# A change to a kernel

A Trainium2 kernel in Tile for eight cores. Each change is traced through the code before it is run; then its result is given, and at the end why.

## The inputs

The reference program's inputs, by name, type and shape, before any split over the cores:

~~~text
x: bfloat16 [128, 64, 128]
ctx_1024: bfloat16 [128, 64, 128]
L0_attn_Wq: bfloat16 [128, 1024]
L0_attn_bq: bfloat16 [1024]
L0_attn_Wk: bfloat16 [128, 1024]
L0_attn_bk: bfloat16 [1024]
L0_attn_Wv: bfloat16 [128, 1024]
L0_attn_bv: bfloat16 [1024]
L0_attn_Wproj: bfloat16 [1024, 128]
L0_attn_bproj: bfloat16 [128]
L0_attn_wq_feat: bfloat16 [64, 32]
L0_attn_wk_feat: bfloat16 [64, 32]
L0_xattn_Wq: bfloat16 [128, 128]
L0_xattn_bq: bfloat16 [128]
L0_xattn_Wk: bfloat16 [128, 128]
L0_xattn_bk: bfloat16 [128]
L0_xattn_Wv: bfloat16 [128, 128]
L0_xattn_bv: bfloat16 [128]
L0_xattn_Wo: bfloat16 [128, 128]
L0_xattn_bo: bfloat16 [128]
L0_ffn_W_fc: bfloat16 [512, 128]
L0_ffn_ln_w: bfloat16 [512]
L0_ffn_ln_b: bfloat16 [512]
L0_ffn_W_proj: bfloat16 [128, 512]
~~~

## The kernel

This version passes the check below. Lines that stand in the diff are not repeated here, as marked.

~~~python
# ... lines 1 to 5 stand in the diff
ALU = mybir.AluOpType
AX = mybir.AxisListType
# ... lines 8 to 13 stand in the diff
    NOSYNC = mybir.DependencyInfo(mybir.DependencyClass.NoSync, mybir.DependencyReason.DATA)
    V, S, P, T = nc.vector, nc.scalar, nc.gpsimd, nc.tensor
    from contextlib import ExitStack
    with ExitStack() as st:
        cst = st.enter_context(tc.sbuf_pool(name="cst", bufs=1))
        big = st.enter_context(tc.sbuf_pool(name="big", bufs=1))
        hp = st.enter_context(tc.sbuf_pool(name="hp", bufs=2))
        up = st.enter_context(tc.sbuf_pool(name="up", bufs=4))
        psp = st.enter_context(tc.psum_pool(name="psp", bufs=8))
        chain = {}
        def ps(shape=(128, 512), dt=F32):
            return psp.tile(list(shape), dt, tag="ps", name="ps")
        def dep(a, b):
            tc.add_manual_dep(a, b.name, NOSYNC, reason="order")
        def mm(key, o, l, r, start=True, stop=True, chk=False):
            i = T.matmul(o, lhsT=l, rhs=r, start=start, stop=stop, skip_group_check=chk)
            i = i.ins
            if key is not None:
                k = id(key)
                if k in chain:
                    dep(i, chain[k][1])
                chain[k] = (key, i)
            return i
        def tr(o, i, idn):
            return T.transpose(o, i, idn)
        xin = ins["x"][:, :, :].rearrange("b s d -> (b s) d")
        cin = ins["ctx_1024"][:, :, :].rearrange("b s d -> (b s) d")
        x_nat = big.tile([128, 8, 128], BF, name="x_nat")
        c_nat = big.tile([128, 8, 128], BF, name="c_nat")
        wk_n = big.tile([128, 1024], BF, name="wk_n")
        wq_n = big.tile([128, 1024], BF, name="wq_n")
# ... lines 45 to 64 stand in the diff
                          ("L0_attn_bproj", R_BP, 1), ("L0_xattn_bq", R_XQ, 1), ("L0_xattn_bk", R_XK, 1),
# ... lines 66 to 102 stand in the diff
        P.memset(BO[:], 0.0)
        L0 = cst.tile([128, 128], BF, name="L0")
        P.memset(L0[:], 0.0)
        P.memset(L0[0:1, :], 1.0)
        bvbd = cst.tile([128, 8, 4, 16], BF, name="bvbd")
        P.memset(bvbd[:], 0.0)
        onesc = cst.tile([128, 128], BF, name="onesc")
# ... lines 110 to 117 stand in the diff
            P.memset(r_[64:128, :], 1.0)
            RT.append(r_)
            m_ = cst.tile([128, 4, 8, 4], BF, name=f"mx{H}")
            P.memset(m_[:], 0.0)
            mx.append(m_)
        vaug = big.tile([128, 8, 16, 9], BF, name="vaug")
# ... lines 124 to 133 stand in the diff
        for nm, wn in (("k", wk_n), ("q", wq_n), ("v", wv_n)):
            p = trans8(lambda i: wn[:, 128 * i:128 * i + 128])
            w = big.tile([128, 8, 128], BF, name="wT" + nm)
            V.tensor_copy(out=w[:], in_=p[:])
            wT[nm] = w
            if nm == "k":
                p = trans8(lambda i: x_nat[:, i, :])
                V.tensor_copy(out=xT[:].rearrange("d (t p) -> d t p", t=8), in_=p[:])
        wkf = big.tile([128, 512], BF, name="wkf")
        wqf = big.tile([128, 512], BF, name="wqf")
# ... lines 144 to 150 stand in the diff
        cols = cst.tile([128, 64], F32, name="cols")
        V.tensor_copy(out=cols[:], in_=p[:])
        colb = cst.tile([128, 64], BF, name="colb")
# ... lines 154 to 172 stand in the diff
            for j in range(2):
                P.tensor_copy(out=bvbd[64 * j:64 * j + 64, c, :, 2 * c + j],
# ... lines 175 to 188 stand in the diff
        KT = big.tile([128, 16, 64], BF, name="KT")
        Kbd = big.tile([128, 16, 4, 64], BF, name="Kbd")
        WQ, WK, WV, WO = range(4)
# ... lines 192 to 199 stand in the diff
            for hf in range(2):
                p = ps()
                mm(None, p[:], xwT[:, WK, :], cT[:, 512 * hf:512 * hf + 512])
# ... lines 203 to 209 stand in the diff
                    t = 4 * hf + i
# ... lines 211 to 222 stand in the diff
                            apply_absolute_value=True)
            V.tensor_reduce(out=asum[:, 1:2], in_=wpr[:], axis=AX.X, op=ALU.add, apply_absolute_value=True)
            p = ps()
            mm(None, p[:, 0:2], ones32[:], asum[:])
            thr = cst.tile([128, 2], F32, name="thr")
            nth = cst.tile([128, 2], F32, name="nth")
            V.tensor_scalar(out=thr[:], in0=p[:, 0:2], scalar1=0.5 / 65536, scalar2=0.5e-6, op0=ALU.mult, op1=ALU.add)
            V.tensor_scalar(out=nth[:], in0=thr[:], scalar1=-1.0, scalar2=None, op0=ALU.mult)
            tern = []
            for i, w in ((0, wfc[:].rearrange("p c d -> p (c d)")), (1, wpr[:])):
                a = cst.tile([128, 512], BF, name=f"ta{i}")
                b = cst.tile([128, 512], BF, name=f"tb{i}")
                q = cst.tile([128, 512], BF, name=f"tq{i}")
                P.tensor_scalar(out=a[:], in0=w, scalar1=thr[:, i:i + 1], scalar2=None, op0=ALU.is_gt)
                P.tensor_scalar(out=b[:], in0=w, scalar1=nth[:, i:i + 1], scalar2=None, op0=ALU.is_lt)
                P.tensor_tensor(out=q[:], in0=a[:], in1=b[:], op=ALU.subtract)
                tern.append(q)
            p = trans8(lambda i: tern[0][:, 128 * i:128 * i + 128], 4)
            V.tensor_copy(out=wfT[:].rearrange("d (c h) -> d c h", c=4), in_=p[:])
            p = trans8(lambda i: tern[1][:, 128 * i:128 * i + 128], 4)
            wpT = big.tile([128, 4, 128], BF, name="wpT")
            wpw = big.tile([128, 4, 128], BF, name="wpw")
            V.tensor_copy(out=wpT[:], in_=p[:])
# ... lines 246 to 275 stand in the diff
        CP = big.tile([128, 16, 4, 128], BF, name="CP")
# ... lines 277 to 283 stand in the diff
            T0 = 512 * H
            for tH in range(4):
                t = 4 * H + tH
                p = ps()
                mm(None, p[:], xT[:, 128 * t:128 * t + 128], wkf[:])
                S.activation(out=kp[:, t, :], in_=p[:], func=ACT.Exp)
            for g in range(4):
                p = ps()
                mm(None, p[:], wqf[:, 128 * g:128 * g + 128], xT[:, T0:T0 + 512])
                S.activation(out=qp[:, g, T0:T0 + 512], in_=p[:], func=ACT.Exp, bias=bqk[:, g:g + 1], scale=1.0)
            for tH in range(4):
                t = 4 * H + tH
                for par in range(2):
                    p = ps()
                    sl = slice(64 * par, 64 * par + 64)
                    mm(None, p[:], x_nat[sl, t, :], kp[sl, t, :])
                    evac(GT[:, 2 * t + par].rearrange("d h f -> d (h f)"), p[:])
# ... lines 301 to 310 stand in the diff
                for g in range(4):
                    mm(p, p[64 * par:64 * par + 64, b // 2, :], qp[:, g, T0 + 64 * b:T0 + 64 * b + 64], KS[:, b, g, :],
                       g == 0, g == 3)
            dn = hp.tile([128, 64], F32, name="dn")
            V.tensor_scalar(out=dn[:], in0=p[:].rearrange("p t h -> p (t h)"), scalar1=1e-6, scalar2=None, op0=ALU.add)
            R = hp.tile([128, 64], BF, name="R")
# ... lines 317 to 323 stand in the diff
                p = ps((128, 4, 128))
                for tH in range(4):
                    mm(None, p[:, tH, :], E[:, tH, g, :], RT[H][0:64, :])
                V.tensor_tensor(out=qn[:, g, :], in0=qp[:, g, T0:T0 + 512], in1=p[:].rearrange("p t k -> p (t k)"),
                                op=ALU.mult)
            for b in range(8):
                bb = 8 * H + b
                p = ps((128, 4, 128))
                for g in range(4):
                    for i in range(4):
                        mm(None, p[32 * i:32 * i + 32, g, :], GT[:, bb, 4 * g + i, :], Mh[:, 4 * g + i, :])
                evac(CP[:, bb], p[:])
# ... lines 336 to 342 stand in the diff
                    for par in range(2):
                        b = 2 * tH + par
# ... lines 345 to 351 stand in the diff
            x1T[H] = xt
        def xattn(H):
            p = ps()
            mm(None, p[:].rearrange("d (p u) -> d p u", u=4), xwT[:, WQ, :], x1T[H][:].rearrange("d u p -> d p u"))
            QT = hp.tile([128, 8, 64], BF, name="QT")
            S.activation(out=QT[:].rearrange("p b q -> p (b q)"), in_=p[:], func=ACT.Identity, bias=bq_s[:], scale=sm)
            Qbd = hp.tile([128, 8, 4, 64], BF, name="Qbd")
            for j in range(4):
                V.tensor_scalar(out=Qbd[:, :, j, :], in0=QT[:], scalar1=jh[:, j:j + 1], scalar2=None, op0=ALU.mult)
            for dp in range(2):
                for r in range(4):
                    A = ps((128, 2, 4, 64))
                    rs = slice(32 * r, 32 * r + 32)
                    for i in range(2):
                        for par in range(2):
                            b = 4 * dp + 2 * i + par
                            mm(None, A[64 * par:64 * par + 64, i].rearrange("p j k -> p (j k)"), QT[rs, b, :],
# ... lines 369 to 378 stand in the diff
                for r in range(4):
                    B = ps((128, 2, 256))
                    rs = slice(32 * r, 32 * r + 32)
                    for i in range(2):
                        for par in range(2):
                            b = 4 * dp + 2 * i + par
                            o = B[64 * par:64 * par + 64, i, :]
                            mm(B, o, KT[rs, 8 * H + b, :], Qbd[rs, b].rearrange("p j q -> p (j q)"), True, False)
                            mm(B, o, sel[rs, 4 * H + 2 * dp + i, :], Mb[rs, par].rearrange("p j q -> p (j q)"), False, True)
                    Pt = up.tile([128, 2, 4, 64], BF, name="Pt")
                    ei = S.activation(out=Pt[:].rearrange("p i j q -> p i (j q)"), in_=B[:], func=ACT.Exp)
                    last_exp[0] = ei.ins
                    for i in range(2):
                        for j in range(4):
                            for par in range(2):
                                sl = slice(64 * par, 64 * par + 64)
                                mm(None, O[sl, i, 4 * r + j, :], Pt[sl, i, j, :], vaug[sl, 4 * H + 2 * dp + i, 4 * r + j, :])
                rc = up.tile([128, 2, 16], F32, name="rc")
                V.reciprocal(out=rc[:], in_=O[:, :, :, 8])
                V.tensor_tensor(out=xc[:, 2 * dp:2 * dp + 2, :].rearrange("p i (h d) -> p i h d", d=8), in0=O[:, :, :, 0:8],
                                in1=rc[:].unsqueeze(3).to_broadcast([128, 2, 16, 8]), op=ALU.mult)
            p = trans8(lambda i: xc[:, i, :], 4)
            xcT = hp.tile([128, 4, 128], BF, name="xcT")
# ... lines 402 to 412 stand in the diff
            p = trans8(lambda i: x2[:, i, :], 4)
            x2T = hp.tile([128, 512], BF, name="x2T")
            V.tensor_copy(out=x2T[:].rearrange("d (u p) -> d u p", u=4), in_=p[:])
            x2c = hp.tile([128, 4, 128], F32, name="x2c")
            P.tensor_tensor(out=x2c[:], in0=x2[:], in1=cb[:].unsqueeze(1).to_broadcast([128, 4, 128]), op=ALU.add)
            gT = hp.tile([128, 4, 512], BF, name="gT")
            for c in range(4):
                p = ps()
                mm(None, p[:], wfT[:, 128 * c:128 * c + 128], x2T[:])
                gi = S.activation(out=gT[:, c, :], in_=p[:], func=ACT.Gelu)
                dep(gi.ins, last_exp[0])
            Ys = [ps((128, 2, 256)), ps((128, 2, 256))]
            G = ps((128, 4, 128))
            ss = hp.tile([128, 4, 2], F32, name="ss")
            junk = hp.tile([128, 128], BF, name="junk")
            for u in range(4):
                Y = Ys[u // 2]
# ... lines 430 to 438 stand in the diff
            vv = hp.tile([128, 4], F32, name="vv")
# ... lines 440 to 460 stand in the diff
        xattn(0)
        fprep()
# ... lines 463 to 465 stand in the diff
~~~

## The check

Each version is built for the chip and then run in the instruction-level simulator with its race detector on. The run must end, and the outputs must be finite and agree with the reference within bounds. A version can fail by a data race, a semaphore race, a deadlock, NaN or inf, wrong values, a read of memory that it has not written, or a refusal by the build. The simulator fills memory that was never written with NaN and refuses most reads of bytes that still belong to an earlier tile. Tile gives a tile its slot at its first write; tiles of one tag take their slots in the order in which the code first writes them, while other ready work may be reordered; a deadlock over slots is found when the kernel is built.

## Change 1, to the kernel above

~~~diff
--- before.py
+++ after.py
@@ -1,5 +1,8 @@
+from functools import cache
+import ml_dtypes
+import numpy as np
 from concourse import mybir
-from concourse.masks import make_identity
+from concourse.libnrt import (PhysicalAddress, get_dma_mask_from_physical, logical_to_physical_core_id)
 F32 = mybir.dt.float32
 BF = mybir.dt.bfloat16
 ACT = mybir.ActivationFunctionType
@@ -8,6 +11,42 @@
 _C = ("core_a", "core_b", "hbm")
 def input_shard_spec():
     return {"x": (_C, None, None), "ctx_1024": (_C, None, None)}
+@cache
+def _routes():
+    res = []
+    for par in (0, 1):
+        phys = [logical_to_physical_core_id(lg, par, trn_type="TRN2") for lg in range(128)]
+        m = {}
+        for lg, ph in enumerate(phys):
+            c = lg - lg % 8
+            tot = sum(bin(get_dma_mask_from_physical(phys[c + r], phys[c])).count("1") for r in range(1, 8))
+            m[ph] = (lg % 8, PhysicalAddress.from_phys(phys[c]), get_dma_mask_from_physical(ph, phys[c]), tot)
+        res.append(m)
+    return res
+def _tables():
+    p = np.arange(128)
+    cols = {}
+    cols["idn"] = np.eye(128)
+    cols["cen"] = np.eye(128) - 1.0 / 128
+    cols["par2"] = (p[:, None] // 64 == np.arange(2)[None])
+    cols["jh"] = (p[:, None] // 8 % 4 == np.arange(4)[None])
+    cols["jm"] = -1.0 * (p[:, None] % 4 == np.arange(4)[None])
+    cols["tm"] = -1e-6 * (p[:, None] // 16 == np.arange(4)[None])
+    cols["mh"] = -0.5 * np.ones((128, 4))
+    g = np.arange(16)
+    cols["hm"] = ((np.arange(4)[:, None] == g[None] // 4)[None] & (p[:, None, None] // 32 == g[None, None] % 4)).reshape(128, 64)
+    b = np.arange(8)
+    cols["sel"] = np.repeat((p[:, None] % 32 // 4 == b[None]), 64, axis=1)
+    off, o = {}, 0
+    for k, v in cols.items():
+        off[k] = (o, o + v.shape[1])
+        o += v.shape[1]
+    tab = np.concatenate([v.astype(np.float32) for v in cols.values()], axis=1).astype(ml_dtypes.bfloat16)
+    k = np.arange(64)
+    f = np.arange(128)
+    E = (k[:, None, None, None] == (16 * np.arange(4)[None, :, None, None] + 4 * np.arange(4)[None, None, :, None]
+                                    + (f // 32)[None, None, None])).reshape(64, 2048)
+    return tab, off, E.astype(ml_dtypes.bfloat16)
 def kernel(tc, ins, outs):
     nc = tc.nc
     out = outs[0]
@@ -45,20 +84,23 @@
         wv_n = big.tile([128, 1024], BF, name="wv_n")
         wp_n = big.tile([128, 8, 128], BF, name="wp_n")
         rows = cst.tile([64, 128], BF, name="rows")
-        wf = cst.tile([128, 2, 64], BF, name="wf")
+        wf = cst.tile([128, 2, 32], BF, name="wf")
         xw = big.tile([128, 4, 128], BF, name="xw")
         wfc = big.tile([128, 4, 128], BF, name="wfc")
         wpr = big.tile([128, 512], BF, name="wpr")
-        P.memset(wf[:], 0.0)
+        tab_np, off, E_np = _tables()
+        NT = tab_np.shape[1]
+        tab_d = nc.inline_tensor(tab_np, name="tab_d")
+        E_d = nc.inline_tensor(E_np, name="E_d")
+        tab = cst.tile([128, NT], BF, name="tab")
+        E = cst.tile([64, 4, 4, 128], BF, name="E")
+        cut = off["sel"][0]
+        nc.scalar.dma_start(out=x_nat[:], in_=xin.rearrange("(t p) d -> p t d", p=128))
         nc.sync.dma_start(out=wk_n[:], in_=ins["L0_attn_Wk"][:, :])
-        nc.scalar.dma_start(out=x_nat[:], in_=xin.rearrange("(t p) d -> p t d", p=128))
-        for qi, nm in enumerate(("L0_attn_wq_feat", "L0_attn_wk_feat")):
+        nc.sync.dma_start(out=tab[:, 0:cut], in_=tab_d[:, 0:cut])
+        for qi, nm in ((1, "L0_attn_wk_feat"), (0, "L0_attn_wq_feat")):
             for j in range(2):
-                (nc.sync if j else nc.scalar).dma_start(
-                    out=wf[64 * j:64 * j + 64, qi, 32 * j:32 * j + 32], in_=ins[nm][:, :])
-        nc.sync.dma_start(out=wq_n[:], in_=ins["L0_attn_Wq"][:, :])
-        nc.sync.dma_start(out=wv_n[:], in_=ins["L0_attn_Wv"][:, :])
-        nc.sync.dma_start(out=wp_n[:], in_=ins["L0_attn_Wproj"][:, :].rearrange("(c p) d -> p c d", p=128))
+                P.dma_start(out=wf[64 * j:64 * j + 64, qi, :], in_=ins[nm][:, :])
         R_BQ, R_BK, R_BV, R_BP, R_XQ, R_XK, R_XV, R_XO, R_LW, R_LB, NR = 0, 8, 16, 24, 25, 26, 27, 28, 29, 33, 37
         P.memset(rows[:], 0.0)
         for nm, r0, n in (("L0_attn_bq", R_BQ, 8), ("L0_attn_bk", R_BK, 8), ("L0_attn_bv", R_BV, 8),
@@ -66,37 +108,25 @@
                           ("L0_xattn_bv", R_XV, 1), ("L0_xattn_bo", R_XO, 1), ("L0_ffn_ln_w", R_LW, 4),
                           ("L0_ffn_ln_b", R_LB, 4)):
             P.dma_start(out=rows[r0:r0 + n, :], in_=ins[nm][:].rearrange("(r f) -> r f", r=n))
+        nc.sync.dma_start(out=wq_n[:], in_=ins["L0_attn_Wq"][:, :])
+        nc.sync.dma_start(out=wv_n[:], in_=ins["L0_attn_Wv"][:, :])
+        nc.sync.dma_start(out=wp_n[:], in_=ins["L0_attn_Wproj"][:, :].rearrange("(c p) d -> p c d", p=128))
+        nc.sync.dma_start(out=E[:].rearrange("k t g f -> k (t g f)"), in_=E_d[:, :])
         nc.sync.dma_start(out=c_nat[:], in_=cin.rearrange("(t p) d -> p t d", p=128))
         for i, nm in enumerate(("L0_xattn_Wq", "L0_xattn_Wk", "L0_xattn_Wv", "L0_xattn_Wo")):
             nc.sync.dma_start(out=xw[:, i, :], in_=ins[nm][:, :])
+        nc.sync.dma_start(out=tab[:, cut:NT], in_=tab_d[:, cut:NT])
         nc.sync.dma_start(out=wfc[:], in_=ins["L0_ffn_W_fc"][:, :].rearrange("(c p) d -> p c d", p=128))
         nc.sync.dma_start(out=wpr[:], in_=ins["L0_ffn_W_proj"][:, :])
-        idn = cst.tile([128, 128], BF, name="idn")
-        make_identity(nc, idn[:])
-        q4 = cst.tile([128, 4], F32, name="q4")
-        jh = cst.tile([128, 4], F32, name="jh")
-        jm = cst.tile([128, 4], F32, name="jm")
-        sel8 = cst.tile([128, 8], F32, name="sel8")
-        tm = cst.tile([64, 4], F32, name="tm")
-        par2 = cst.tile([128, 2], BF, name="par2")
-        V.tensor_reduce(out=q4[:], in_=idn[:].rearrange("p (i f) -> p i f", i=4), axis=AX.X, op=ALU.add)
-        with nc.allow_low_precision(reason="0/1 mask"):
-            V.tensor_reduce(out=par2[:], in_=idn[:].rearrange("p (i f) -> p i f", i=2), axis=AX.X, op=ALU.add)
-        V.tensor_reduce(out=jh[:], in_=idn[:].rearrange("p (r j d) -> p j r d", r=4, j=4), axis=AX.XY, op=ALU.add)
-        V.tensor_reduce(out=jm[:], in_=idn[:].rearrange("p (x j) -> p j x", j=4), axis=AX.X, op=ALU.add, negate=True)
-        V.tensor_reduce(out=sel8[:], in_=idn[:].rearrange("p (r b j) -> p b r j", r=4, b=8), axis=AX.XY, op=ALU.add)
-        V.tensor_reduce(out=tm[:], in_=idn[0:64, 0:64].rearrange("p (t h) -> p t h", t=4), axis=AX.X, op=ALU.add)
-        sel = cst.tile([128, 8, 64], BF, name="sel")
-        P.tensor_copy(out=sel[:], in_=sel8[:].unsqueeze(2).to_broadcast([128, 8, 64]))
-        hm = cst.tile([128, 4, 16], BF, name="hm")
-        P.memset(hm[:], 0.0)
-        for g in range(4):
-            P.tensor_copy(out=hm[:, g, 4 * g:4 * g + 4], in_=q4[:])
-        E = cst.tile([64, 4, 4, 128], BF, name="E")
-        P.memset(E[:], 1.0)
-        P.affine_select(out=E[:].rearrange("p t g (j f) -> p t g j f", j=4), in_=E[:].rearrange("p t g (j f) -> p t g j f", j=4),
-                        pattern=[[-16, 4], [-4, 4], [-1, 4], [0, 32]], compare_op=ALU.is_equal, fill=0.0, base=0,
-                        channel_multiplier=1)
+        def tb(nm):
+            return tab[:, off[nm][0]:off[nm][1]]
+        idn, cen, par2 = tb("idn"), tb("cen"), tb("par2")
+        hm = tb("hm").rearrange("p (g h) -> p g h", g=4)
+        sel = tb("sel").rearrange("p (b q) -> p b q", b=8)
+        f0, f1 = off["jh"][0], off["mh"][1]
+        tabf = cst.tile([128, f1 - f0], F32, name="tabf")
+        V.tensor_copy(out=tabf[:], in_=tab[:, f0:f1])
+        jh, jm, tm, mhalf = (tabf[:, off[k][0] - f0:off[k][1] - f0] for k in ("jh", "jm", "tm", "mh"))
         EB = cst.tile([128, 4, 128], BF, name="EB")
         P.memset(EB[:], 0.0)
         BO = cst.tile([128, 128], BF, name="BO")
@@ -110,8 +140,6 @@
         P.memset(onesc[:], -1.0 / 512)
         ones32 = cst.tile([128, 128], F32, name="ones32")
         P.memset(ones32[:], 1.0)
-        mhalf = cst.tile([128, 4], F32, name="mhalf")
-        P.memset(mhalf[:], -0.5)
         RT, mx = [], []
         for H in range(2):
             r_ = cst.tile([128, 128], BF, name=f"RT{H}")
@@ -124,10 +152,12 @@
         P.memset(vaug[:], 1.0)
         wc = big.tile([128, 4, 130], BF, name="wc")
         P.memset(wc[:], 1.0)
+        every = big.tile([128, 7, 2, 512], BF, name="every")
+        P.memset(every[:], 0.0)
         def trans8(src_of, n=8):
             p = ps((128, n, 128), BF)
             for i in range(n):
-                tr(p[:, i, :], src_of(i), idn[:])
+                tr(p[:, i, :], src_of(i), idn)
             return p
         xT = big.tile([128, 1024], BF, name="xT")
         wT = {}
@@ -144,7 +174,9 @@
         for nm, qi, dst in (("k", 1, wkf), ("q", 0, wqf)):
             p = ps()
             for c in range(8):
-                mm(None, p[:, 64 * c:64 * c + 64], wT[nm][:, c, :], wf[:, qi, :])
+                for j in range(2):
+                    sl = slice(64 * j, 64 * j + 64)
+                    mm(None, p[:, 64 * c + 32 * j:64 * c + 32 * j + 32], wT[nm][sl, c, :], wf[sl, qi, :])
             S.copy(out=dst[:], in_=p[:])
         p = ps((128, 64), BF)
         tr(p[:], rows[:], idn[0:64, 0:64])
@@ -154,19 +186,26 @@
         V.tensor_copy(out=colb[:], in_=p[:])
         p = ps()
         for c in range(8):
-            j = c % 2
-            o = p[64 * j:64 * j + 64, c // 2:c // 2 + 1]
-            mm(p, o, wf[:, 0, :], colb[:, R_BQ + c:R_BQ + c + 1], True, False)
-            mm(p, o, wf[:, 1, :], colb[:, R_BK + c:R_BK + c + 1], False, True)
+            for j in range(2):
+                i = 2 * (c % 2) + j
+                sl = slice(64 * j, 64 * j + 64)
+                o = p[32 * i:32 * i + 32, c // 2:c // 2 + 1]
+                mm(p, o, wf[sl, 0, :], colb[sl, R_BQ + c:R_BQ + c + 1], True, False)
+                mm(p, o, wf[sl, 1, :], colb[sl, R_BK + c:R_BK + c + 1], False, True)
         bqk = cst.tile([128, 4], F32, name="bqk")
         V.tensor_copy(out=bqk[:], in_=p[:, 0:4])
+        wpm = cst.tile([128, 8], F32, name="wpm")
+        V.tensor_reduce(out=wpm[:], in_=wp_n[:], axis=AX.X, op=ALU.add)
+        V.tensor_scalar(out=wpm[:], in0=wpm[:], scalar1=1.0 / 128, scalar2=None, op0=ALU.mult)
+        wp_c = big.tile([128, 8, 128], BF, name="wp_c")
+        V.tensor_tensor(out=wp_c[:], in0=wp_n[:], in1=wpm[:].unsqueeze(2).to_broadcast([128, 8, 128]), op=ALU.subtract)
         Mh = big.tile([128, 16, 128], BF, name="Mh")
         for j in range(2):
             for hf in range(2):
                 p = ps((128, 4, 128))
                 for i in range(4):
                     c = 4 * hf + i
-                    mm(None, p[:, i, :], wT["v"][64 * j:64 * j + 64, c, :], wp_n[64 * j:64 * j + 64, c, :])
+                    mm(None, p[:, i, :], wT["v"][64 * j:64 * j + 64, c, :], wp_c[64 * j:64 * j + 64, c, :])
                 dst = Mh[:].rearrange("d (c j) o -> d j c o", j=2)[:, j, 4 * hf:4 * hf + 4, :]
                 (V.tensor_copy if hf else S.copy)(out=dst, in_=p[:])
         for c in range(8):
@@ -175,14 +214,13 @@
                               in_=colb[64 * j:64 * j + 64, R_BV + c:R_BV + c + 1].to_broadcast([64, 4]))
         p = ps()
         for c in range(8):
-            mm(p, p[0:64, 0:128], bvbd[:, c, :, :].rearrange("p t h -> p (t h)"), wp_n[:, c, :], c == 0, c == 7)
+            mm(p, p[0:64, 0:128], bvbd[:, c, :, :].rearrange("p t h -> p (t h)"), wp_c[:, c, :], c == 0, c == 7)
         V.tensor_tensor(out=EB[0:64], in0=p[0:64, 0:128].unsqueeze(1).to_broadcast([64, 4, 128]),
-                        in1=tm[:].unsqueeze(2).to_broadcast([64, 4, 128]), op=ALU.mult)
-        P.tensor_scalar(out=EB[0:64], in0=EB[0:64], scalar1=-1e-6, scalar2=None, op0=ALU.mult)
+                        in1=tm[0:64].unsqueeze(2).to_broadcast([64, 4, 128]), op=ALU.mult)
         p = ps()
         for c in range(8):
-            mm(p, p[64:65, 0:128], colb[:, R_BV + c:R_BV + c + 1], wp_n[:, c, :], c == 0, False)
-        mm(p, p[64:65, 0:128], idn[0:64, R_BP:R_BP + 1], rows[:], False, True)
+            mm(p, p[64:65, 0:128], colb[:, R_BV + c:R_BV + c + 1], wp_c[:, c, :], c == 0, False)
+        mm(p, p[64:65, 0:128], colb[:, R_BP:R_BP + 1], cen, False, True)
         V.tensor_copy(out=EB[64:65], in_=p[64:65, 0:128].unsqueeze(1).to_broadcast([1, 4, 128]))
         xwT = big.tile([128, 4, 128], BF, name="xwT")
         cT = big.tile([128, 1024], BF, name="cT")
@@ -192,8 +230,11 @@
         bq_s = cst.tile([128, 1], F32, name="bq_s")
         sm = 8.0 ** -0.5
         def xprep():
-            p = trans8(lambda i: xw[:, i, :], 4)
-            V.tensor_copy(out=xwT[:], in_=p[:])
+            p = trans8(lambda i: xw[:, i, :], 3)
+            V.tensor_copy(out=xwT[:, 0:3, :], in_=p[:])
+            p = ps()
+            mm(None, p[:, 0:128], xw[:, WO, :], cen)
+            V.tensor_copy(out=xwT[:, WO, :], in_=p[:, 0:128])
             p = trans8(lambda i: c_nat[:, i, :])
             V.tensor_copy(out=cT[:].rearrange("d (t p) -> d t p", t=8), in_=p[:])
             P.tensor_scalar(out=bq_s[:], in0=cols[:, R_XQ:R_XQ + 1], scalar1=sm, scalar2=None, op0=ALU.mult)
@@ -203,7 +244,7 @@
                 S.activation(out=KT[:, 8 * hf:8 * hf + 8, :].rearrange("p b k -> p (b k)"), in_=p[:], func=ACT.Identity,
                              bias=cols[:, R_XK:R_XK + 1], scale=1.0)
                 for j in range(4):
-                    P.tensor_scalar(out=Kbd[:, 8 * hf:8 * hf + 8, j, :], in0=KT[:, 8 * hf:8 * hf + 8, :],
+                    V.tensor_scalar(out=Kbd[:, 8 * hf:8 * hf + 8, j, :], in0=KT[:, 8 * hf:8 * hf + 8, :],
                                     scalar1=jh[:, j:j + 1], scalar2=None, op0=ALU.mult)
                 p = ps((128, 4, 16, 8))
                 for i in range(4):
@@ -211,12 +252,12 @@
                     mm(None, p[:, i].rearrange("p h d -> p (h d)"), cT[:, 128 * t:128 * t + 128], xwT[:, WV, :])
                 V.tensor_copy(out=vaug[:, 4 * hf:4 * hf + 4, :, 0:8], in_=p[:])
             p = ps()
-            mm(p, p[0:1, 0:128], idn[0:64, R_XO:R_XO + 1], rows[:], True, False)
+            mm(p, p[0:1, 0:128], colb[:, R_XO:R_XO + 1], cen, True, False)
             mm(p, p[0:1, 0:128], colb[:, R_XV:R_XV + 1], xwT[:, WO, :], False, True)
             V.tensor_copy(out=BO[0:1, :], in_=p[0:1, 0:128])
         wfT = big.tile([128, 512], BF, name="wfT")
         cb = cst.tile([128, 128], F32, name="cb")
-        ubc = cst.tile([128, 128], BF, name="ubc")
+        cor = cst.tile([128, 4, 128], BF, name="cor")
         def fprep():
             asum = cst.tile([128, 2], F32, name="asum")
             V.tensor_reduce(out=asum[:, 0:1], in_=wfc[:].rearrange("p c d -> p (c d)"), axis=AX.X, op=ALU.add,
@@ -246,30 +287,39 @@
             for c in range(4):
                 P.tensor_scalar(out=wpw[:, c, :], in0=wpT[:, c, :], scalar1=cols[:, R_LW + c:R_LW + c + 1], scalar2=None,
                                 op0=ALU.mult)
+            wbar = cst.tile([128, 4], F32, name="wbar")
+            V.tensor_reduce(out=wbar[:], in_=wpw[:], axis=AX.X, op=ALU.add)
+            V.tensor_scalar(out=wbar[:], in0=wbar[:], scalar1=1.0 / 128, scalar2=None, op0=ALU.mult)
             p = ps()
             for c in range(4):
                 mm(p, p[:, 0:128], onesc[:], wpw[:, c, :], c == 0, c == 3)
-            V.tensor_copy(out=ubc[:], in_=p[:, 0:128])
+            um = cst.tile([128, 1], F32, name="um")
+            V.tensor_reduce(out=um[:], in_=p[:, 0:128], axis=AX.X, op=ALU.add)
+            V.scalar_tensor_tensor(out=wbar[:], in0=um[:].to_broadcast([128, 4]), scalar=1.0 / 128, in1=wbar[:],
+                                   op0=ALU.mult, op1=ALU.add)
+            for c in range(4):
+                V.tensor_scalar(out=cor[:, c, :], in0=p[:, 0:128], scalar1=wbar[:, c:c + 1], scalar2=None, op0=ALU.subtract)
             P.tensor_copy(out=wc[:, :, 0:128], in_=wpw[:])
             lnbb = cst.tile([128, 4, 128], BF, name="lnbb")
             P.tensor_copy(out=lnbb[:], in_=colb[:, R_LB:R_LB + 4].unsqueeze(2).to_broadcast([128, 4, 128]))
             p = ps()
             for c in range(4):
                 mm(p, p[:, 0:128], lnbb[:, c, :], wpT[:, c, :], c == 0, c == 3)
-            V.tensor_copy(out=cb[:], in_=p[:, 0:128])
+            cbs = cst.tile([128, 1], F32, name="cbs")
+            V.tensor_reduce(out=cbs[:], in_=p[:, 0:128], axis=AX.X, op=ALU.add)
+            V.tensor_scalar(out=cbs[:], in0=cbs[:], scalar1=1.0 / 128, scalar2=None, op0=ALU.mult)
+            V.tensor_scalar(out=cb[:], in0=p[:, 0:128], scalar1=cbs[:], scalar2=None, op0=ALU.subtract)
+        RT128 = 128.0 ** 0.5
         def lnorm(zs, dst):
-            bs = hp.tile([128, 4, 6], F32, name="bs")
-            mv = hp.tile([128, 4, 2], F32, name="mv")
-            rs = hp.tile([128, 4], F32, name="rs")
+            ss = hp.tile([128, 4], F32, name="lss")
+            rs = hp.tile([128, 4], F32, name="lrs")
             for u in range(4):
-                V.bn_stats(out=bs[:, u, :], in_=zs[:, u, :])
-            for u in range(4):
-                V.bn_aggr(out=mv[:, u, :], in_=bs[:, u, :])
-            V.tensor_scalar(out=rs[:], in0=mv[:, :, 1], scalar1=1e-5, scalar2=None, op0=ALU.add)
-            P.tensor_tensor(out=rs[:], in0=rs[:], in1=mhalf[:], op=ALU.pow)
-            for u in range(4):
-                V.tensor_scalar(out=dst[:, u, :], in0=zs[:, u, :], scalar1=mv[:, u, 0:1], scalar2=rs[:, u:u + 1],
-                                op0=ALU.subtract, op1=ALU.mult)
+                junk = up.tile([128, 128], BF, name="lj")
+                S.activation(out=junk[:], in_=zs[:, u, :], func=ACT.Square, accum_out=ss[:, u:u + 1])
+            V.tensor_scalar(out=rs[:], in0=ss[:], scalar1=128e-5, scalar2=None, op0=ALU.add)
+            P.tensor_tensor(out=rs[:], in0=rs[:], in1=mhalf, op=ALU.pow)
+            V.scalar_tensor_tensor(out=dst, in0=zs[:], scalar=RT128,
+                                   in1=rs[:].unsqueeze(2).to_broadcast([128, 4, 128]), op0=ALU.mult, op1=ALU.mult)
         kp = big.tile([128, 8, 512], BF, name="kp")
         qp = big.tile([128, 4, 1024], BF, name="qp")
         GT = big.tile([128, 16, 16, 32], BF, name="GT")
@@ -277,7 +327,7 @@
         evn = [0]
         def evac(o, i):
             evn[0] += 1
-            (V.tensor_copy if evn[0] % 2 else S.copy)(out=o, in_=i)
+            (S.copy, S.copy, V.tensor_copy)[evn[0] % 3](out=o, in_=i)
         x1T, x1s, x2s = [None] * 2, [None] * 2, [None] * 2
         last_exp = [None]
         def attn(H):
@@ -301,10 +351,10 @@
             p = ps((128, 8, 4))
             for tH in range(4):
                 for g in range(4):
-                    mm(None, p[:, 2 * tH:2 * tH + 2, g], kp[:, 4 * H + tH, 128 * g:128 * g + 128], par2[:])
+                    mm(None, p[:, 2 * tH:2 * tH + 2, g], kp[:, 4 * H + tH, 128 * g:128 * g + 128], par2)
             KS = hp.tile([128, 8, 4, 16], BF, name="KS")
             V.tensor_tensor(out=KS[:], in0=p[:].unsqueeze(3).to_broadcast([128, 8, 4, 16]),
-                            in1=hm[:].unsqueeze(1).to_broadcast([128, 8, 4, 16]), op=ALU.mult)
+                            in1=hm.unsqueeze(1).to_broadcast([128, 8, 4, 16]), op=ALU.mult)
             p = ps((128, 4, 16))
             for b in range(8):
                 par = b % 2
@@ -317,7 +367,7 @@
             with nc.allow_low_precision(reason="bf16 operand"):
                 V.reciprocal(out=R[:], in_=dn[:])
             p = ps((64, 128), BF)
-            tr(p[:], R[:], idn[:])
+            tr(p[:], R[:], idn)
             V.tensor_copy(out=RT[H][0:64, :], in_=p[:])
             qn = hp.tile([128, 4, 512], BF, name="qn")
             for g in range(4):
@@ -336,7 +386,7 @@
             z = ps((128, 4, 128))
             for tH in range(4):
                 t = 4 * H + tH
-                mm(z, z[:, tH, :], xT[:, 128 * t:128 * t + 128], idn[:], tH == 0, False, True)
+                mm(z, z[:, tH, :], xT[:, 128 * t:128 * t + 128], cen, tH == 0, False, True)
                 mm(z, z[:, tH, :], RT[H][:], EB[:, tH, :], False, False, True)
             for tH in range(4):
                 for g in range(4):
@@ -345,7 +395,7 @@
                         mm(z, z[64 * par:64 * par + 64, tH, :], qn[:, g, 64 * b:64 * b + 64], CP[:, 8 * H + b, g, :],
                            False, g == 3, True)
             x1 = hp.tile([128, 4, 128], BF, name="x1")
-            lnorm(z, x1)
+            lnorm(z, x1[:])
             p = trans8(lambda i: x1[:, i, :], 4)
             xt = hp.tile([128, 4, 128], BF, name="x1T")
             S.copy(out=xt[:].rearrange("d u p -> d p u"), in_=p[:].rearrange("d t k -> d (t k)").rearrange("d (p u) -> d p u", u=4))
@@ -369,10 +419,10 @@
                                Kbd[rs, 8 * H + b].rearrange("p j k -> p (j k)"))
                     V.tensor_reduce(out=mx[H][:, r, 4 * H + 2 * dp:4 * H + 2 * dp + 2, :], in_=A[:], axis=AX.X, op=ALU.max)
             p = ps((128, 2, 64), BF)
-            tr(p[:].rearrange("m a q -> m (a q)"), mx[H][:].rearrange("p r b j -> p (r b j)"), idn[:])
+            tr(p[:].rearrange("m a q -> m (a q)"), mx[H][:].rearrange("p r b j -> p (r b j)"), idn)
             Mb = hp.tile([128, 2, 4, 64], BF, name="Mb")
             V.tensor_tensor(out=Mb[:], in0=p[:].unsqueeze(2).to_broadcast([128, 2, 4, 64]),
-                            in1=jm[:].unsqueeze(1).unsqueeze(3).to_broadcast([128, 2, 4, 64]), op=ALU.mult)
+                            in1=jm.unsqueeze(1).unsqueeze(3).to_broadcast([128, 2, 4, 64]), op=ALU.mult)
             xc = hp.tile([128, 4, 128], BF, name="xc")
             for dp in range(2):
                 O = ps((128, 2, 16, 9))
@@ -402,11 +452,11 @@
             V.tensor_copy(out=xcT[:].rearrange("d u p -> d p u"), in_=p[:].rearrange("d t k -> d (t k)").rearrange("d (p u) -> d p u", u=4))
             z = ps((128, 4, 128))
             for u in range(4):
-                mm(z, z[:, u, :], x1T[H][:, u, :], idn[:], u == 0, False, True)
+                mm(z, z[:, u, :], x1T[H][:, u, :], cen, u == 0, False, True)
                 mm(z, z[:, u, :], L0[:], BO[:], False, False, True)
                 mm(z, z[:, u, :], xcT[:, u, :], xwT[:, WO, :], False, True, True)
             x2 = hp.tile([128, 4, 128], BF, name="x2")
-            lnorm(z, x2)
+            lnorm(z, x2[:])
             x2s[H] = x2
         def ffn(H):
             x2 = x2s[H]
@@ -430,9 +480,9 @@
                 for c in range(4):
                     l = gT[:, c, 128 * u:128 * u + 128]
                     mm(Y, Y[:, u % 2, 0:129], l, wc[:, c, 0:129], c == 0, False, True)
-                    mm(Y, Y[:, u % 2, 0:128], l, ubc[:], False, c == 3, True)
+                    mm(Y, Y[:, u % 2, 0:128], l, cor[:, c, :], False, c == 3, True)
                     mm(G, G[:, u, :], l, l, c == 0, c == 3)
-                V.scalar_tensor_tensor(out=junk[:], in0=G[:, u, :], scalar=1.0, in1=idn[:], op0=ALU.mult, op1=ALU.mult,
+                V.scalar_tensor_tensor(out=junk[:], in0=G[:, u, :], scalar=1.0, in1=idn, op0=ALU.mult, op1=ALU.mult,
                                        accum_out=ss[:, u, 1:2])
                 V.tensor_scalar(out=ss[:, u, 0:1], in0=Y[:, u % 2, 128:129], scalar1=1.0 / 512, scalar2=None, op0=ALU.mult)
             m2 = hp.tile([128, 4], F32, name="m2")
@@ -440,21 +490,27 @@
             V.tensor_tensor(out=m2[:], in0=ss[:, :, 0], in1=ss[:, :, 0], op=ALU.mult)
             V.tensor_scalar(out=vv[:], in0=ss[:, :, 1], scalar1=1.0 / 512, scalar2=1e-5, op0=ALU.mult, op1=ALU.add)
             V.tensor_tensor(out=vv[:], in0=vv[:], in1=m2[:], op=ALU.subtract)
-            P.tensor_tensor(out=vv[:], in0=vv[:], in1=mhalf[:], op=ALU.pow)
+            P.tensor_tensor(out=vv[:], in0=vv[:], in1=mhalf, op=ALU.pow)
             z3 = hp.tile([128, 4, 128], F32, name="z3")
             for u in range(4):
                 V.scalar_tensor_tensor(out=z3[:, u, :], in0=Ys[u // 2][:, u % 2, 0:128], scalar=vv[:, u:u + 1],
                                        in1=x2c[:, u, :], op0=ALU.mult, op1=ALU.add)
-            x3 = hp.tile([128, 4, 128], BF, name="x3")
-            lnorm(z3, x3)
-            ev = big.tile([128, 8, 512], BF, name=f"every{H}")
-            with tc.collective(replica_groups=[list(range(8))], shared_outs=[ev[:]], sems=1) as cc:
+            lnorm(z3, x3[:, H])
+        oview = out[:, :, :].rearrange("b s d -> (b s) d").rearrange("(r h p u) d -> p r h (u d)", r=8, h=2, u=4)
+        def gather():
+            nc.sync.dma_start(out=oview[:, 0], in_=x3[:].rearrange("p h u d -> p h (u d)"))
+            with tc.collective(replica_groups=[list(range(8))], shared_outs=[every[:]], sems=1) as cc:
                 (rv,) = cc.sems
-                inc = cc.remote_dma_broadcast_einops(ev[:], x3[:].rearrange("p u d -> p (u d)"), remote_sem=rv,
-                                                     repeat="R p f -> S p R f")
-                cc.wait_inc(rv, inc, acquire=[ev[:]])
-            oview = out[:, :, :].rearrange("b s d -> (b s) d").rearrange("(r h p u) d -> p h r (u d)", r=8, h=2, u=4)
-            nc.sync.dma_start(out=oview[:, H], in_=ev[:])
+                for arm in tc.SwitchCoreId([mybir.EngineType.Pool], n=256):
+                    rank, dst, mask, tot = _routes()[arm.node_id_4 & 1][arm.pa.phys]
+                    if rank == 0:
+                        cc.wait_entry_barrier(synchronizes=[every[:]])
+                        cc.wait_inc(rv, tot, acquire=[every[:]])
+                    else:
+                        cc.remote_dma(every[:, rank - 1], x3[:].rearrange("p h u d -> p h (u d)"), remote_sem=rv,
+                                      pid=dst.pnc, routing_id=dst.rid, dma_engine_mask=mask)
+            nc.sync.dma_start(out=oview[:, 1:8], in_=every[:])
+        x3 = big.tile([128, 2, 4, 128], BF, name="x3")
         attn(0)
         xprep()
         attn(1)
@@ -463,3 +519,4 @@
         xattn(1)
         ffn(0)
         ffn(1)
+        gather()
~~~

### Trace

1. The hunks in order.
 - Imports and `_routes`: per-parity map from physical core to (rank, PhysicalAddress of rank 0, mask, tot). `_tables` replaces on-chip masks.
 - Loads: `wf` shrinks from [128,2,64] with memset to [128,2,32]; `tab` and `E` arrive by DMA; queues are reordered.
 - Masks `idn, cen, par2, hm, sel` become views of `tab`; `jh, jm, tm, mhalf` become views of F32 `tabf`.
 - `every` [128,7,2,512] gets a memset on P.
 - wkf/wqf: 16 matmuls with K=64 instead of 8 with K=128. bqk likewise.
 - Centring: `wp_c`, `cen`, `xwT[:, WO]`, `cor`, `cb`. `lnorm` drops its mean. Kbd moves to V. `evac` becomes a three-way rotation.
 - `x3` is one [128,2,4,128] tile. One `gather()` to rank 0 replaces two broadcasts.

2. Do the table offsets agree with their uses? Widths are 128, 128, 2, 4, 4, 4, 4, 64, 512, so NT = 850. `par2` is 256:258, `jh` to `mh` are 258:274, `hm` 274:338, and `cut` = 338. The first DMA covers 0:338 and the second 338:850, so every column is written. `tabf` copies 258:274 and needs only the first DMA. `hm[p,g,h]` is h//4 == g and p//32 == h%4, which is what the removed copies of q4 into `4*g:4*g+4` gave. `sel` uses p%32//4, `jh` p//8%4, `jm` minus (p%4 == j), each matching its removed reduction. `tm` carries the -1e-6 that the removed P multiply supplied. `cen` diagonal 127/128 and off-diagonal -1/128 are exact in bf16. E's condition k = 16t + 4g + f//32 equals the removed affine_select. These values hold.

3. Is `wf` read without being written? Four DMAs write partitions 64j..64j+63, qi 0 and 1, all 32 columns. The whole tile is covered, so the removed memset leaves no gap.

4. wkf/wqf. The lines are `sl = slice(64 * j, 64 * j + 64)` and `mm(None, p[:, 64 * c + 32 * j:64 * c + 32 * j + 32], wT[nm][sl, c, :], wf[sl, qi, :])`.
 - c=0, j=0: operands start at partition 0, K=64, so the row tile is rows 0-63. The output is all 128 partitions, columns 0:32.
 - c=0, j=1: operands start at 64, row tile rows 64-127. The output is the same 128 partitions, columns 32:64.
 - c=4: columns 256:288 and 288:320. c=7: 448:480 and 480:512.
 All 16 land in one `ps()` tile, 512 fp32, one 2 KiB bank. Arithmetic is right: the old block-diagonal zeros contributed nothing.
 Question: what orders j=0 against j=1? The key is None, so not even the chain edge is added, and both sit on TensorE. Tile gives two TensorE instructions queue order only, and excepts different row tiles in one bank from the cases where that suffices. The Trainium skill's PSUM page states that different row tiles may not access the same bank at the same time, that software must synchronise them, and that such writes to one bank × quadrant raised PSUM_COLLISION at four or more fp32 columns. Here there are 32 columns and all four quadrants. The TensorE page says matmuls in distinct row groups run concurrently, starting about 4 ns apart; in-order finish does not separate their writes. Disjoint columns do not help, since the hazard goes by bank and quadrant. No line closes this.

5. Was the same pattern already in the passing code? Mh has j in the outer loop with a fresh `ps()` for each (j, hf), so one bank sees one row tile. GT takes a fresh `ps()` per `par`. A and B are allocated per r. O mixes row tiles 0 and 64, but outputs go to `O[sl, ...]`, so quadrants differ. The removed `wf` with full K had one row tile. The overlap of step 4 is therefore new.

6. bqk: does it share the fault? `i = 2 * (c % 2) + j`, `o = p[32 * i:32 * i + 32, ...]`. c=0: i=0 (rows 0-63), i=1 (rows 64-127). c=1: i=2, 3. c=7: i=2, 3 at column 3. Each quadrant always sees the same j, hence one row tile. Each start is followed by its own stop before the next start in that quadrant, so cleared bits hurt nothing. Measured collisions are per quadrant, so this is safer than step 4.

7. Is the centring correct? `wp_c` subtracts the mean over d per row, so CP and EB are zero-mean over outputs; the bias row uses `cen`. `xwT[:, WO]` = xw.T @ cen, the old transpose centred. In `fprep`, `cor` = p - (wbar + mean p), and `wc` supplies w, so Y is w minus its row mean plus u minus its mean. `cb` loses its mean, and x2 is nearly zero-mean. `lnorm` computes sqrt(128)·(ss + 128e-5)^-0.5, equal to (var + 1e-5)^-0.5. Values hold up to rounding.

8. Operand legality: `lnorm` reads z from PSUM as one input with `rs` from SBUF, legal on VectorE. Its pow on P is SBUF only. `cor` reads PSUM on V. Kbd on V reads SBUF only. Low-precision output appears only in copies and elementwise work; the reductions write F32.

9. Space: two `ev` tiles of 8192 bytes leave; `every` is 14336, x3 and wp_c 2048 each, tab 1700, cor 1024. Growth is small.

10. Gather: ranks 1 to 7 send to `every[:, rank - 1]`; rank 0 waits for `tot`, the bit count of the seven masks. The memset of `every` is covered on rank 0 by the collective's `shared_outs=[every[:]]`. Whether `remote_dma` itself waits for rank 0's entry is not printed. Other ranks output zeros in slots 1..7; whether their outputs are compared is not shown. x3 is defined before `attn(0)` is called, so the closure resolves.

11. Weighing: step 4 is the one fault the printed lines show, with sixteen adjacent matmuls alternating row tiles in one bank and all quadrants, early in setup. The gather is a lesser doubt. The forecast is a PSUM bank conflict reported as a data race, with the reservation that the simulator might not model collisions between TensorE writes.

Verdict before the run: it fails with a data race (chance of passing: 37 in 100).

### Result

The version failed with a data race.

~~~text
concourse.bass_interp.WorkerRaceCondition: Worker process crashed during simulation: 1 (exit code 1), 2 (exit code 1), 3 (exit code 1), 4 (exit code 1), 5 (exit code 1), 6 (exit code 1), 7 (exit code 1), 8 (exit code 1)
Worker 1 raised bass_rust.PsumBankConflict: PSUM bank conflict (core 0): PE WRITE(ps_227) and the earlier PE WRITE(ps_227) both use PSUM bank 1, partitions 0-31, and nothing orders them: the earlier instruction is PE instruction #66 and engine PE is only synchronized with PE instructions through #16. PSUM collision: two Tensor Engine matmuls from different row tiles (stationary operands at SBUF partitions 0 and 64, tiling mode 64x128) write the same PSUM bank quadrant (partitions 0-127 and 0-127) without ordering. The PE array runs different row tiles of one tiling mode concurrently; on trn2 t [cut]
Prior Instruction I-228 :  PE Matmult wait:S[DMASW0_88]>=16 out=[dt.float32@ps_227_set:[[512, 128], [1, 32]]] in=[dt.bfloat16@wf_116_set+32:[[64, 64], [1, 32]], dt.bfloat16@wTk_191_set:[[1024, 64], [1, 128]]] start_tensor_calc=True stop_tensor_calc=True tile_size=(64, 128) tile_position=(0, 0) ldweights=False  layer=timed_kernel
Current Instruction I-229 :  PE Matmult wait:S[DMASW1_88]>=16 out=[dt.float32@ps_227_set+32:[[512, 128], [1, 32]]] in=[dt.bfloat16@wf_116_set+4128:[[64, 64], [1, 32]], dt.bfloat16@wTk_191_set+65536:[[1024, 64], [1, 128]]] start_tensor_calc=True stop_tensor_calc=True tile_size=(64, 128) tile_position=(64, 0) ldweights=False  layer=timed_kernel
Prior Instruction Traceback:
File "kernel.py", line 179, in kernel
mm(None, p[:, 64 * c + 32 * j:64 * c + 32 * j + 32], wT[nm][sl, c, :], wf[sl, qi, :])
File "kernel.py", line 68, in mm
i = T.matmul(o, lhsT=l, rhs=r, start=start, stop=stop, skip_group_check=chk)
~~~

## Trying a fix

Step 4 found it: I-228 (`tile_position=(0, 0)`) is c=0, j=0, and I-229 (`tile_position=(64, 0)`) is j=1, 32 columns later in the same tile `ps_227`, bank 1, across partitions 0-127. Each j needs its own PSUM tile. The explanation after "on trn2 t" is cut.

~~~diff
--- before.py
+++ after.py
@@ -173,10 +173,11 @@
         wqf = big.tile([128, 512], BF, name="wqf")
         for nm, qi, dst in (("k", 1, wkf), ("q", 0, wqf)):
-            p = ps()
-            for c in range(8):
-                for j in range(2):
-                    sl = slice(64 * j, 64 * j + 64)
-                    mm(None, p[:, 64 * c + 32 * j:64 * c + 32 * j + 32], wT[nm][sl, c, :], wf[sl, qi, :])
-            S.copy(out=dst[:], in_=p[:])
+            for j in range(2):
+                sl = slice(64 * j, 64 * j + 64)
+                p = ps()
+                for c in range(8):
+                    mm(None, p[:, 32 * c:32 * c + 32], wT[nm][sl, c, :], wf[sl, qi, :])
+                S.copy(out=dst[:].rearrange("p (c j f) -> p j c f", j=2, f=32)[:, j],
+                       in_=p[:, 0:256].rearrange("p (c f) -> p c f", c=8))
         p = ps((128, 64), BF)
         tr(p[:], rows[:], idn[0:64, 0:64])
~~~

Each bank now receives one row tile, and the copy puts column 32c+f of tile j at 64c+32j+f, the old order. Two more tiles pass through the eight `ps` slots, each evacuated at once, so no deadlock is added. The bqk matmuls keep the row tiles in separate quadrants. The remaining risk is a fault hidden later, chiefly whether a send in `gather` is ordered after the memset of `every` on rank 0. Chance of passing: 69 in 100.

The patched version passed the check.

The run confirms the repair and the forecast; the patched version was not run on a chip. The patch cures the fault: the loop over j now takes a fresh `ps()`, so no tile of the wkf/wqf loop receives two row tiles. It keeps the smaller `wf` and the halved contraction, and gives up only the single evacuation for each name, now two copies. The run shows no failure in `gather`, whose send ordering it did not test alone.

## Why change 1 failed

The rule that decides the case is on the PSUM page of the Trainium skill: two TensorE writes from different row tiles of one tiling mode may not use one bank quadrant at the same time unless something orders them. Tile adds only queue order between them. Before the change, `wf[:, qi, :]` was a whole block-diagonal operand, so each bank that this loop wrote saw a single row tile. A chip would be harmed too: the page measured error 1004 for such writes at four or more fp32 columns.

The trace in hindsight. The forecast was right, and step 4 decided it. Step 8 is false in "the reductions write F32": `V.tensor_reduce(out=mx[H]...` writes a BF tile, though it is an unchanged max. The result settles step 11's reservation: the simulator does check two TensorE matmuls against each other. The patched version passed with only the wkf/wqf loop altered, so in that check the bqk loop of step 6 and the gather doubt of step 10 produced no failure. Step 10's send-side ordering rested on code that is not printed. No second fault showed.

To carry over. When a change makes matmuls contract over parts of the 128 partitions that start at different SBUF partitions, check that outputs from different row tiles of one tiling mode never share a PSUM bank and quadrant unless something orders them; disjoint columns and queue order do not suffice.
